# A change to a kernel

A Trainium2 kernel in raw Bass. Each change is traced through the code before it is run; then its result is given, and at the end why.

## The inputs

From the reference program:

~~~python
kernel_name = 'mk_gnn_preln_d2_gnn_r16_b816f7'
~~~

The reference program's inputs, by name, type and shape:

~~~text
x: float32 [6250, 128]
src: int32 [206250]
dst: int32 [206250]
L0_gnn_W_enc: float32 [128, 128]
L0_gnn_b_enc: float32 [128]
L0_gnn_msg_W1: float32 [2, 128, 256]
L0_gnn_msg_b1: float32 [2, 128]
L0_gnn_msg_W2: float32 [2, 128, 128]
L0_gnn_msg_b2: float32 [2, 128]
L0_gnn_upd_W: float32 [2, 128, 256]
L0_gnn_upd_b: float32 [2, 128]
L0_gnn_ln_g: float32 [2, 128]
L0_gnn_ln_b: float32 [2, 128]
L0_gnn_W_out: float32 [128, 128]
L0_gnn_b_out: float32 [128]
L1_gnn_Wl: float32 [3, 128, 128]
L1_gnn_bl: float32 [3, 128]
L1_gnn_Wr: float32 [3, 128, 128]
~~~

## The kernel

This version passes the check below. Parts that the changes do not touch are left out, as marked.

~~~python
from contextlib import ExitStack
import concourse.bass as bass
from concourse import mybir
F32 = mybir.dt.float32
BF16 = mybir.dt.bfloat16
F16 = mybir.dt.float16
I32 = mybir.dt.int32
U8 = mybir.dt.uint8
F32R = mybir.dt.float32r
ALU = mybir.AluOpType
ACT = mybir.ActivationFunctionType
AX = mybir.AxisListType.X
N = 6250
E = 206250
D = 128
P = 125
NT = N // P
ET = E // P
PAIRS = ET // 2
L0 = 2
# ... lines 21 to 24 left out
CP = 2
CROW = CP * D
TOP = 14
LP = 2
STACKED = 96
W = D + 1
CELL = 128
# ... lines 32 to 46 left out
WIDE = 112
SAMPLE = 33
RG = 4
# ... lines 50 to 55 left out
GW = 32
KS = (NT + 3) // 4
# ... lines 58 to 60 left out
BAND = GW // 2
# ... lines 62 to 64 left out
SPAN = [3, 4]
# ... lines 66 to 74 left out
assert NT * P == N and ET * P == E and NT % 2 == 0 and ET % 2 == 0
# ... lines 76 to 84 left out
TB = 10
NB_LOOPS = NT // TB
assert NB_LOOPS * TB == NT and TB % 2 == 0 and TB % PB == 0
DUOS = NT // 2
PER = TB // 2
# ... lines 90 to 92 left out
        self.eng, self.sem, self.base, self.k, self.i, self.per = eng, sem, 0, 0, None, 0
# ... lines 94 to 101 left out
    def last(self):
        self.after(self.now())
    def enter(self, i, per):
        self.base, self.k, self.i, self.per = self.base + self.k, 0, i, per
    def leave(self, times):
        assert self.k == self.per, (self.k, self.per)
        self.base, self.k, self.i = self.base + times * self.per, 0, None
def build(nc, x, src, dst, W_enc, b_enc, msg_W1, msg_b1, msg_W2, msg_b2, upd_W, upd_b, ln_g, ln_b,
          W_out, b_out, Wl, bl, Wr, out):
    with ExitStack() as ctx:
        def sb(name, shape, dt=F32):
            return ctx.enter_context(nc.sbuf_tensor(name, shape, dt))
        def sem(name):
# ... lines 115 to 121 stand in the diff
        slots_dram = [nc.dram_tensor(f"slots_turned_{n}", [NT + 2, KS, RG * CELL], dt, kind="Internal").ap() for n, dt in (("from", F16), ("to", U8))]
        regroup_dram = nc.dram_tensor("slots_regrouped", [128, 2, RG, NT * KS], BF16, kind="Internal").ap()
        stack_dram = nc.dram_tensor("rows_stacked", [RG * GW, NT, CROW], F16, kind="Internal").ap()
        Hf = sb("Hf", [128, (NT + 1) * D])
        Hs = Hf[0:P, :].rearrange("p (t d) -> p t d", d=D)
        H = Hs[:, 1:NT + 1, :]
        AGGf = sb("AGGf", [128, (NT + 1) * W])
        AGGs = AGGf[0:P, :].rearrange("p (t d) -> p t d", d=W)
        AGG = AGGs[:, 1:NT + 1, :]
        selfs = sb("selfs", [128, NT + 1])
        half = NT * ROW // 2
        tab_at = (nc.sbuf_base + 31) // 32 * 32
        tabf = sb("tabf", [128, 2 * half])
# ... lines 135 to 140 stand in the diff
        regroup = tabf[:, half:half + RG * (NT + 1) * KS].bitcast(BF16).rearrange("p (a j t k) -> p a j t k", a=2, j=RG, k=KS)
        AGG1 = tabf[0:P, 0:NT * W].rearrange("p (t d) -> p t d", d=W)
        GSUM = [tabf[0:P, u * NT * D:(u + 1) * NT * D].rearrange("p (t d) -> p t d", d=D) for u in range(2)]
        HT = Hf.rearrange("p (t d) -> p t d", d=D)[:, 1:NT + 1, 0:P]
        X = tabf[0:P, NT * 2 * D:NT * 3 * D].rearrange("p (t d) -> p t d", d=D)
        XT = tabf[:, NT * 2 * D:NT * 3 * D].rearrange("p (t d) -> p t d", d=D)[:, :, 0:P]
        wT = sb("wT", [D, NW, D])
        wM = sb("wM", [D, L0, D])
        bias = sb("bias", [P, NB, D])
        cols = sb("cols", [D, NC])
        cupd = sb("cupd", [P, D])
        b2upd = sb("b2upd", [P, L0, D])
        abias = sb("abias", [P, L0, 2, D])
        ident = sb("ident", [128, 128])
        before = sb("before", [P, P])
# ... lines 156 to 173 left out
        ident_h = sb("ident_h", [128, 128], F16)
# ... lines 175 to 183 left out
        zrow = sb("zrow", [P, W])
        to_slots = sb("to_slots", [128, RG, NT + 1, KS], BF16)
        row32 = sb("row32", [CP * GW, 1])
# ... lines 187 to 206 left out
        def carver(memory, words):
            at = [0]
            def carve(shape, dt=F32):
# ... lines 210 to 212 left out
                size = (n + 1) // 2 if dt in (BF16, F16) else n
# ... lines 214 to 221 left out
        carve = carver(tabf[:, 0:(NW + L0) * D], (NW + L0) * D)
# ... lines 223 to 250 left out
        rows = carve([P, 2, 2, CP, D], F16)
        part = carve([P, 2, 2, D])
# ... lines 253 to 255 left out
        toN = [carve([P, n * RG * CELL], F16) for n in SPAN]
        toB = [carve([STACKED, n * RG * CELL], F16) for n in SPAN]
        toE = [carve([128, n, RG, GW]) for n in SPAN]
        cur = carve([STACKED, 2, RG, D], F16)
        ovrows = carve([128, CP, D], F16)
        carve = carver(arena[:, STAGE_WORDS:], arena_words - STAGE_WORDS)
        slist = [[None, None], [None, None]]
        for n in range(2):
            slist[0][n] = [carve([128, 4 * RG * CELL], F16), carve([CP * GW, RG * CELL]).bitcast(U8)]
        msgs = carve([128, CELL_RING, RG, W + 1])
        carve = carver(tabf[:, NT * 2 * D:2 * half], 2 * half - NT * 2 * D)
        stack_in = [carve([CP * GW, RG, D], F16) for _ in range(2)]
        for n in range(2):
            slist[1][n] = [carve([128, 4 * RG * CELL], F16), carve([CP * GW, RG * CELL]).bitcast(U8)]
        carve = carver(arena, arena_words)
        oneE = carve([128, MARKS, max(MARKED) * GROUP, 2, 126], BF16)
        cells = carve([128, RING, GROUP, 126], F16)
        curS2 = carve([128, 2 * NT, 2, 2], BF16)
        kept = [arena[:, STAGE_WORDS + n * kept_words:STAGE_WORDS + (n + 1) * kept_words].bitcast(F16) for n in range(KEPT_BUFFERS)]
        carve = carver(Hf, NT * D)
# ... lines 276 to 284 left out
        carve = carver(tabf[:, (NW + L0) * D:half], half - (NW + L0) * D)
        from_slots = carve([128, RG, NT, KS], BF16)
        ovint = carve([128, RG, PAIRED], I32)
        carve = carver(Hf, NT * D)
# ... lines 289 to 330 left out
        STb = carve([TURNED, 2, 2, CELL], F16)
# ... lines 332 to 348 left out
        s_const = sem("constants_ready")
# ... lines 350 to 409 left out
        o_nless = sem("sort_starts_and_fill_summed")
        o_lo = sem("sort_starts_ready")
        o_win = sem("sort_windows_loaded")
        o_read = sem("sort_window_read")
        o_cell = sem("sort_cells_ready")
        o_tot = sem("sort_totals_ready")
        o_totc = sem("sort_totals_copied")
        o_rank = sem("sort_ranks_ready")
        o_rkc = sem("sort_ranks_copied")
        o_prod = sem("sort_ranks_picked")
        o_s = sem("sort_source_tiles_ready")
        o_kj = sem("sort_slot_starts_ready")
        o_pool = sem("sort_gpsimd_step")
# ... lines 423 to 429 stand in the diff
        o_turn = sem("sort_slots_turned")
        o_ST = sem("sort_turned_copied")
        o_store = [sem(f"sort_slots_stored{u}") for u in range(2)]
        o_dve = sem("sort_vector_step")
        o_flag = sem("sort_overflow_fill_and_flag_ready")
        f_stack = [sem(f"cells_stack_stored{c}") for c in range(3)]
        f_stk = [sem(f"cells_tile_rows_loaded{w}") for w in range(2)]
        f_table = sem("cells_source_rows_stored")
        f_list = [[sem(f"cells_slot_list_loaded{w}_{n}") for n in range(2)] for w in range(2)]
        f_cur = [sem(f"cells_tile_rows_copied{n}") for n in range(2)]
        f_one = sem("cells_count_column_set")
        f_toN = sem("cells_node_onehots_ready")
        f_toE = sem("cells_slot_onehots_ready")
# ... lines 443 to 449 left out
        h_rows = sem("linear_rows_stored")
# ... lines 451 to 467 left out
        def rows_of_x(dram, sbuf):
            by_row = dram.rearrange("(t p) d -> p t d", p=P)
            return [(by_row[a:b], sbuf[a:b]) for a, b in ((0, WIDE), (WIDE, P))]
# ... lines 471 to 474 left out
        def hold(eng, name, s, value):
            eng.wait_ge(s, value)
            eng.sem_inc(gate[name], 1)
# ... lines 478 to 483 left out
        def edge_sp(sp, k, miss):
            with sp.If(miss < 1):
                cells_sp(sp, k) if k < L0 else linear_sp(sp, k - L0)
            with sp.If(miss > 0):
                general_sp(sp, k)
                if k == L0 + L1 - 1:
                    sp.wait_ge(s_agg, L0 + L1)
                    for b in range(1, NB_LOOPS):
                        store_result(sp, slice((b - 1) * TB, b * TB))
# ... lines 493 to 514 left out
        def columns(numbers, width, count):
            a = numbers[:, 0:width].rearrange("p (o n e) -> p o n e", o=1, e=2)
            return a.to_broadcast([128, count, width // 2, 2])
        def along(values, width):
            c = values.shape[1]
            return values.rearrange("p c (o e) -> p c o e", o=1).to_broadcast([128, c, width // 2, 2])
        def twice(a):
            return a.rearrange("p (t o) -> p t o", o=1).to_broadcast([128, BOTH, 2])
        def sort_sp(sp, load_weights):
            def windows(at):
                for u in range(2):
                    for g in range(RG):
                        start = sp.value_load(loi[0:1, at(g, u)], min_val=0, max_val=E - WIN)
                        c = u * COLS + g * RK
                        for n, ends in enumerate((src, dst)):
# ... lines 530 to 532 left out
            for part in range(2):
                sp.wait_ge(o_read, part + 1)
                windows(lambda g, u: slice(g * (NT + 2) + u + 2 * part + 2, g * (NT + 2) + u + 2 * part + 3))
                load_weights(part)
# ... lines 537 to 540 left out
            for n, held in enumerate((from_slots, to_slots)):
                for j in range(RG):
                    sp.dma_start(regroup_dram[:, n, j].rearrange("(g r) e -> r g e", g=RG),
                                 held[j * GW:(j + 1) * GW, :, 0:NT].rearrange("r g t k -> r g (t k)")).then_inc(o_move, 16)
            for g in range(RG):
                sp.dma_start(ovidx[g * GW:(g + 1) * GW], ovint[SPARE_J * GW:(SPARE_J + 1) * GW, g, :]).then_inc(o_move, 16)
        def sort_pool(pool, prepare_weights, scale_weights):
            step = Steps(pool, o_pool)
            def starts(m, v):
# ... lines 550 to 553 left out
                step.did(pool.tensor_scalar(f[0], s_of[:, v], float(GW), 1.0, ALU.mult, ALU.add))
# ... lines 555 to 559 left out
                a = step.did(pool.tensor_scalar(f[1], q[2], float(4 * GW), None, ALU.mult))
# ... lines 561 to 571 left out
        def sort_pe(pe, prepare_weights):
            pe.wait_ge(s_const, 1)
            for c in range(NB_LOOPS):
                pe.wait_ge(o_less, c + 1)
                for t in range(c * TB, (c + 1) * TB):
                    m = pe.matmul(psCount[0:1, 0:RG * (NT + 2)], ones_bf[0:P, 0:1], less[:, t, :], start=t == 0, stop=t == NT - 1)
            m.then_inc(o_nless, 1)
            def ranks(n, u, starting=False):
# ... lines 580 to 587 left out
                for g in range(RG):
# ... lines 589 to 592 left out
                    for part in (range(FORE), range(FORE, RK)):
                        for k in part[:-1]:
                            pe.matmul(bk[:, k + 1:part.stop, :], ones_bf[:], cell[:, g, k:k + 1, :].to_broadcast([128, part.stop - 1 - k, NT]),
# ... lines 596 to 598 left out
                    m = pe.matmul(bk[:, FORE:RK, :], ones_bf[:], rtot[:, u, g:g + 1, :].to_broadcast([128, RK - FORE, NT]), start=False, stop=True)
                    if g % 2:
                        m.then_inc(o_rank, 1)
            def overflow(m):
# ... lines 603 to 605 left out
                pe.matmul(at, below_bf[:], otot.rearrange("p (g o) -> p g o", o=1).to_broadcast([128, 2 * RG, RK]), start=True, stop=False)
                pe.matmul(psOver, ones_bf[0:1, :], band[0:1, :], start=False, stop=False)
                for k in range(RK - 1):
                    o = pe.matmul(at[:, :, k + 1:RK], ident_bf[:], beyond[:, :, k:k + 1].to_broadcast([128, 2 * RG, RK - 1 - k]),
# ... lines 610 to 679 left out
        def sort_act(act, prepare_weights):
# ... lines 681 to 703 left out
            def keep_slots(n, u, tile, turned):
# ... lines 705 to 707 left out
                act.copy(to_slots[:, :, tile, :], view[:, :, KW:KW + KS].rearrange("p g (o k) -> p g o k", o=1))
# ... lines 709 to 757 left out
        def sort_dve(dve, input_step):
# ... lines 759 to 762 left out
            grid = [P, TB, RG * (NT + 2)]
            for c in range(NB_LOOPS):
                at = slice(c * TB, (c + 1) * TB)
                dve.tensor_tensor(less[:, at, :], samp[:, at].rearrange("p (t o) -> p t o", o=1).to_broadcast(grid),
                                  starts_at[0:P].rearrange("p g t -> p (g t)").rearrange("p (o e) -> p o e", o=1).to_broadcast(grid), ALU.is_lt
# ... lines 768 to 772 left out
            def find_cells(m, v, tiles):
# ... lines 774 to 780 left out
                b = step.did(dve.tensor_tensor(local.rearrange("p (u c) -> p u c", u=2), to.rearrange("p (u c) -> p u c", u=2),
                                               tilec[:, 0, tiles].rearrange("p (u o) -> p u o", o=1).to_broadcast([128, 2, COLS]), ALU.subtract))
# ... lines 783 to 821 left out
            def place(m, v, starting=False):
                a = step.did(dve.scalar_tensor_tensor(out=keep, in0=rank, scalar=float(GW), in1=others[:, v], op0=ALU.is_lt, op1=ALU.mult))
# ... lines 824 to 846 left out
            def pick_and_find(m, n, v, w, tiles, starting):
# ... lines 848 to 868 left out
                b = step.did(dve.tensor_tensor(local.rearrange("p (u c) -> p u c", u=2), to.rearrange("p (u c) -> p u c", u=2),
                                               tilec[:, 0, tiles].rearrange("p (u o) -> p u o", o=1).to_broadcast([128, 2, COLS]), ALU.subtract))
# ... lines 871 to 890 left out
                p = step.did(dve.scalar_tensor_tensor(out=keep, in0=rank, scalar=float(GW), in1=others[:, v], op0=ALU.is_lt, op1=ALU.mult))
# ... lines 892 to 925 left out
            def find_slots(m, starting=False):
                dve.wait_ge(o_ovr, m + 1)
                a = step.did(dve.scalar_tensor_tensor(out=oslot, in0=psOver, scalar=float(SPARE_J * GW + 1), in1=over, op0=ALU.add, op1=ALU.mult))
# ... lines 929 to 966 left out
            spare = slice(SPARE_J * GW, (SPARE_J + 1) * GW)
            step.did(dve.tensor_scalar(filled, to_slots[:, :, 0:NT].rearrange("p g t k -> p g (t k)"), 0.0, None, ALU.is_gt))
            step.did(dve.tensor_scalar(in_band[:], row1[:], float(SPARE_J * GW + BAND), None, ALU.is_le))
# ... lines 970 to 1027 left out
        def cells_sp(sp, l):
            def lists(kk, w, half, at, free):
                sp.wait_ge(f_toN, free)
                ks = HALVES[kk % 2]
                k0, k1 = ks[3 * half], ks[part_end(kk, half)] + 1
                for a, rows in ((0, 128), (1, CP * GW)):
                    sp.dma_start(slist[w][half][a][0:rows, 0:(k1 - k0) * RG * CELL], slots_dram[a][at, k0:k1, :]
                                 .rearrange("o k e -> o (k e)").to_broadcast([rows, (k1 - k0) * RG * CELL])).then_inc(f_list[w][half], 16)
            def stack(w, at, free):
                sp.wait_ge(f_cur[1], free)
                for c in range(CP):
                    sp.dma_start(stack_in[w][c * GW:(c + 1) * GW], stack_dram[:, at, c * D:(c + 1) * D].rearrange("(g i) o d -> (o i) g d", g=RG)).then_inc(f_stk[w], 16)
            for u in range(2):
                sp.wait_ge(o_store[u], 32 * (SORTS // 2 + 1))
            for w in range(2):
                if w and l == 0:
                    sp.wait_ge(s_h, 1 + NB_LOOPS)
                for half in range(2):
# ... lines 1046 to 1055 stand in the diff
                        stack(w, slice(w, w + 1), 1 + tiles_before(2 * l, False))
            sp.wait_ge(f_stack[1], 32 * (l + 1))
            for h in range(2):
                kk = 2 * l + h
                def ask(i, w):
                    for half in range(2):
                        lists(kk, 1 - w, half, bass.ds(i * 2 + (w + 2), 1), i * 4 + part_done(kk, w - 1, half))
                        if half == 0:
                            stack(1 - w, bass.ds(i * 2 + (w + 1), 1), i * 2 + (1 + tiles_before(kk, False) + w))
                def pair(i):
                    for w in range(2):
                        ask(i, w)
                if h:
                    with sp.Fori(0, NT // 2 - 1) as i:
                        pair(i)
                else:
# ... lines 1072 to 1075 left out
                    with sp.Fori(1, TB * (NB_LOOPS - 1) // 2 - 1) as i:
                        pair(i)
                    sp.wait_ge(f_stack[2], 16 * (l + 1))
                    with sp.Fori(TB * (NB_LOOPS - 1) // 2 - 1, NT // 2 - 1) as i:
                        pair(i)
                for half in range(2):
                    lists(kk, 1, half, slice(NT, NT + 1), part_done(kk, NT - 3, half))
                    if half == 0:
                        stack(1, slice(NT - 1, NT), 1 + tiles_before(kk, False) + NT - 2)
                if h == 0:
                    for half in range(2):
                        lists(kk + 1, 0, half, slice(1, 2), part_done(kk, NT - 2, half))
                        if half == 0:
                            stack(0, slice(0, 1), 1 + tiles_before(kk, False) + NT - 1)
                else:
                    lists(kk, 0, 0, slice(NT, NT + 1), part_done(kk, NT - 2, 0))
                    stack(0, slice(NT - 1, NT), 1 + tiles_before(kk, False) + NT - 1)
# ... lines 1093 to 1101 stand in the diff
            def far_rows(t):
                pool.tensor_copy(ovcur[:, 0:1], ovidx[:, bass.ds(t, 1)]).then_inc(f_ovi, 1)
                hold(pool, "pool", f_ovi, t + (l * PAIRED + 1))
# ... lines 1105 to 1111 stand in the diff
                pool.wait_ge(f_over, i * 16 + (l * PAIRED + 1) * 16)
                pool.sem_inc(f_far, 2)
        def cells_pe(pe, l):
            for h in range(2):
                kk = 2 * l + h
                n, ks = VISIT[h], HALVES[h]
                def gather(i, pos):
                    at, tile = pos % n, pos // n
                    if at in (0, 3):
                        half = part_of(at)
                        pe.wait_ge(f_cur[half], i + (tiles_before(kk, half == 0) + tile + 1 + half))
                        pe.wait_ge(f_toN, i * 2 + part_done(kk, tile, half))
                    pe.wait_ge(f_msg, before_visit(i, kk, pos))
# ... lines 1125 to 1127 left out
                    part = part_of(at)
                    for g in range(RG):
                        here = (at - 3 * part) * RG * CELL + g * CELL
                        for p in range(CP):
                            for j in range(RG):
                                q = j * GW
                                s = 4 * k + j
                                if s < NT:
                                    fr, rows = toN[part][:, here + q:here + q + GW], TABH[:, 0, s, p, :]
                                elif j == SPARE_J:
                                    fr, rows = ident_h[:, g * GW:(g + 1) * GW], ovrows[:, p, :]
                                else:
                                    continue
                                pe.matmul(psCell[b][q:q + GW, g * D:(g + 1) * D], fr, rows, start=g == 0 and p == 0, stop=False,
                                          tile_position=(0, q), skip_group_check=True)
                        for j in range(RG):
                            q = j * GW
                            m = pe.matmul(psCell[b][q:q + GW, g * D:(g + 1) * D], toB[part][:, here + q:here + q + GW], cur[:, part, g, :],
# ... lines 1146 to 1148 left out
                def scatter(i, pos):
# ... lines 1150 to 1155 left out
                    for g in range(RG):
                        q = g * GW
                        m = pe.matmul(psA[half][q:q + GW, 0:W], toE[half][:, pos - 3 * half, g, :], msgs[:, SLOT[pos], g, 0:W], start=first,
                                      stop=pos == part_end(kk, half), tile_position=(0, q), skip_group_check=True)
                    m.then_inc(f_sca, 1)
                pe.wait_ge(f_one, 4 * (l + 1))
# ... lines 1162 to 1168 left out
        def cells_act(act, l):
            def own_rows(half, u, loaded, free):
# ... lines 1171 to 1173 left out
                act.copy(cur[0:CP * GW, half], stack_in[u]).then_inc(f_cur[half], 1)
# ... lines 1175 to 1192 left out
        def cells_dve(dve, l):
            for h in range(2):
                kk = 2 * l + h
                n = VISIT[h]
                def by_node(i, w, tile, half):
# ... lines 1198 to 1203 left out
                    dve.tensor_scalar(toB[half][0:CP * GW, span], slist[v][half][1][:, span], row32[:], None, ALU.is_equal).then_inc(f_toN, 1)
                def by_slot(i, w, tile, half):
                    count = positions(kk, half)
                    grid = [128, count, RG, GW]
                    at = slice(w + tile, w + tile + 1) if isinstance(i, int) else bass.ds(i * 2 + (w + tile), 1)
                    k0 = HALVES[h][3 * half]
                    dve.wait_ge(f_sca, i * (2 * n) + visit_done(w + tile - 1, kk, part_end(kk, half)))
                    dve.tensor_tensor(toE[half][:, 0:count], col1[:, 0:GW].rearrange("p (o u e) -> p o u e", o=1, u=1).to_broadcast(grid),
                                      to_slots[:, :, at, k0:k0 + count].rearrange("p g o k -> p (o k) g").rearrange("p k (g e) -> p k g e", e=1)
                                      .to_broadcast(grid), ALU.is_equal).then_inc(f_toE, 1)
                def sums(half, at, done, before):
                    hold(dve, "dve", f_sca, done)
                    hold(dve, "dve", f_add[1 - half], before)
                    dve.tensor_tensor(AGGs[:, at, :], AGGs[:, at, :], part_sums(half, 0, W), ALU.add).then_inc(f_add[half], 1)
                if h == 0:
                    dve.wait_ge(m_self, (l + 1) * DUOS)
                    dve.wait_ge(m_low, (l + 1) * DUOS)
# ... lines 1221 to 1226 stand in the diff
                        sums(1, bass.ds(i * 2 + w, 1), i * (2 * n) + visit_done(w - 1, kk, n - 1), i * 2 + (kk * NT + w + 1))
                        by_slot(i, w, 0, 1)
                        by_node(i, w, 1, 0)
                        sums(0, bass.ds(i * 2 + (w + 1), 1), i * (2 * n) + visit_done(w, kk, 2), i * 2 + (kk * (NT + 1) + w + 2))
                        by_slot(i, w, 1, 0)
                sums(1, slice(NT, NT + 1), visit_done(NT - 1, kk, n - 1), (kk + 1) * NT + 1)
            dve.wait_ge(f_add[1], 1 + 2 * (l + 1) * (NT + 1))
            dve.wait_ge(f_add[0], 1 + 2 * (l + 1) * NT)
            dve.sem_inc(s_agg, 1)
        def kept_chunk(i, l, c):
            return i * (UNITS // 2) + ((l - 1) * PAIRED * (UNITS // 2) + c)
        def linear_sp(sp, l):
            if l == 0:
# ... lines 1240 to 1259 left out
            for b in range(NB_LOOPS):
                with sp.Fori(b * PER, (b + 1) * PER) as i:
                    loads(i)
                if b:
                    sp.wait_ge(p_done, (NT + 1) * l + 1 + TB * b)
                    store_result(sp, slice((b - 1) * TB, b * TB))
# ... lines 1266 to 1272 left out
        def linear_pool(pool, l):
            def own_slots(tile, u):
                at = u * NT
                for a in range(2):
                    pool.tensor_copy(curS2[:, at:at + 4 * FULL, a, :].rearrange("p (k j) e -> p k j e", j=RG),
                                     regroup[:, a, :, tile, 0:FULL].rearrange("p j o k -> p k j o").to_broadcast([128, FULL, RG, 2]))
                    o = pool.tensor_copy(curS2[:, at + 4 * FULL:at + NT, a, :], regroup[:, a, 0:2, tile, FULL].to_broadcast([128, 2, 2]))
                o.then_inc(l_own, 1)
            def far_rows(i):
                hold(pool, "pool", l_ovd[1], i + (l * PAIRED + 1))
                pool.tensor_copy(ovcur[:, 0:1], ovidx[:, bass.ds(i, 1)]).then_inc(l_ovi, 1)
                hold(pool, "pool", l_ovi, i + (l * PAIRED + 1))
                pool.indirect_dma_start(ovrow[:], None, rows_dram, bass.IndirectOffsetOnAxis(ap=ovcur[:, 0:1], axis=0)
                                        ).then_inc(l_ovr, 16)
            if l == 0:
                pool.memset(cells[:], 0.0).then_inc(l_clear, 1)
                hold(pool, "pool", l_clear, 1)
                hold(pool, "pool", l_list, 16)
                pool.memset(regroup[:, :, :, NT, :], 0.0).then_inc(l_clear, 1)
                hold(pool, "pool", l_clear, 2)
# ... lines 1293 to 1299 stand in the diff
                    hold(pool, "pool", l_from, marked(i, -1))
                    own_slots(bass.ds(i * 2 + 1, 1), 1)
                    hold(pool, "pool", l_from, marked(i, batch_of(LAST[0])))
                    own_slots(bass.ds(i * 2 + 2, 1), 0)
        def linear_pe(pe, l):
            def count(i, pos):
                b = pos % BODY % RING
                n = batch_of(pos % BODY)
                if pos % BODY == BEGIN[n]:
                    pe.wait_ge(l_from, marked(i, n + BATCH * (pos // BODY)))
                pe.wait_ge(l_Cc, before_it(i, l, pos, RING))
                for c in range(GROUP):
                    at = (pos % BODY - BEGIN[n]) * GROUP + c
                    m = pe.matmul(psMsg[b][0:P, c * P:(c + 1) * P], oneE[:, n % MARKS, at, 0, 0:P], oneE[:, n % MARKS, at, 1, 0:P],
# ... lines 1314 to 1344 left out
            if l:
                pe.wait_ge(s_tab, (l + 1) * NB_LOOPS)
# ... lines 1347 to 1370 left out
        def counts_dve(dve, l):
            def onehots(i, n):
# ... lines 1373 to 1376 left out
                for a, numbers in enumerate((col1, colg)):
# ... lines 1378 to 1432 left out
        def general_sp(sp, k):
            if k < L0:
                sp.wait_ge(m_low, (k + 1) * DUOS)
            else:
                sp.wait_ge(s_tab, (k - L0 + 1) * NB_LOOPS)
            sp.dma_start(srci, src.rearrange("(p t) -> p t", p=P)).then_inc(s_e, 16)
            sp.dma_start(dsti, dst.rearrange("(p t) -> p t", p=P)).then_inc(s_e, 16)
            sp.wait_ge(s_const, 1)
            if k:
                sp.wait_ge(g_back, 32 * k)
            for u in range(2):
                sp.dma_start(sums_dram[u][0:N, :].rearrange("(t p) d -> p t d", p=P),
                             zrow[:].rearrange("p (o d) -> p o d", o=1).to_broadcast([P, NT, W])
                             ).then_inc(g_zero, 16)
            if k < L0:
                for n in range(2):
# ... lines 1449 to 1455 stand in the diff
            for u, to in enumerate((AGG, AGG1) if k < L0 else GSUM):
                sp.dma_start(to, sums_dram[u][0:N, 0:to.shape[2]].rearrange("(t p) d -> p t d", p=P)).then_inc(g_back, 16)
        def general_pool(pool, k):
            hold(pool, "pool", s_e, 32 * (k + 1))
            pool.memset(msg[:, :, D:W], 1.0)
            hold(pool, "pool", g_zero, 32 * (k + 1 + min(k + 1, L0)) + 16 * max(k + 1 - L0, 0))
            for u in range(2):
                pool.dma_start(sums_dram[u][N:N + P, :], zrow[:]).then_inc(g_add[k // 2][u], 16)
            tables = 2 if k < L0 else 1
            done = 2 * PAIRS * k + 2
            with pool.Fori(0, PAIRS) as i:
                hold(pool, "pool", g_msg, i * 2 + done)
                hold(pool, "pool", g_widx, i * 2 + done)
# ... lines 1469 to 1472 left out
                for u in range(2):
                    if k >= L0:
                        pool.indirect_dma_start(part[:, u, 0, :], None, nodes_dram, bass.IndirectOffsetOnAxis(ap=sidx[:, u:u + 1], axis=0)
# ... lines 1476 to 1523 left out
        def block_of(c):
            return slice(c * TB, (c + 1) * TB)
# ... lines 1526 to 1583 left out
        def high_act(act, l, q):
            act.wait_ge(m_raw, l * DUOS + q + 1)
            act.copy(TABH[:, :, duo(q), 0, :], raws[:, q % 3].rearrange("p t n d -> p n t d")).then_inc(m_hi, 1)
# ... lines 1587 to 1596 left out
        def first_act(act):
            act.wait_ge(o_move, 48 * RG)
            act.wait_ge(s_h, 1 + NB_LOOPS)
# ... lines 1600 to 1641 left out
        def norm_at(l, second, c):
            if l + 1 < L0:
                return l * NB_LOOPS + c
            order = sorted([(c * PER + PER - 1, 0, c) for c in range(NB_LOOPS)] + [(c * PER + PER - 1 + MULT, 1, c) for c in range(NB_LOOPS)])
            return l * NB_LOOPS + [o[1:] for o in order].index((second, c))
# ... lines 1647 to 1663 left out
        def split_dve(dve, l, p):
            if 0 <= p - MULT < DUOS:
# ... lines 1666 to 1670 left out
                dve.tensor_tensor(raws[:, q % 3].rearrange("p t n d -> p t (n d)"), psAB[q % 2][0:P, :].rearrange("p (t e) -> p t e", t=2),
                                  abias[:, l:l + 1].rearrange("p o n d -> p o (n d)").to_broadcast([P, 2, 2 * D]), ALU.add).then_inc(m_raw, 1)
# ... lines 1673 to 1739 left out
        def low_pool(pool, l, q):
            hold(pool, "pool", m_hi, l * DUOS + q + 1)
            pool.tensor_tensor(TABH[:, :, duo(q), 1, :], raws[:, q % 3].rearrange("p t n d -> p n t d"), TABH[:, :, duo(q), 0, :], ALU.subtract
                               ).then_inc(m_low, 1)
        def first_pool(pool):
            hold(pool, "pool", o_ST, SORTS)
            for c in range(NB_LOOPS):
# ... lines 1747 to 1749 left out
        def between_pool(pool, l):
            last = l + 1 == L0
            def bias_rows(q):
# ... lines 1753 to 1758 left out
                pool.tensor_tensor(spread[:, q % 3], spread[:, q % 3], bias[:, B_UPD + l:B_UPD + l + 1, :].to_broadcast([P, 2, D]), ALU.add
# ... lines 1760 to 1762 left out
            for q in range(3):
                bias_rows(q)
            for p in range(DUOS + LOW):
                q = p - PER
                if last and q == 0:
                    hold(pool, "pool", s_x, 64)
                if last and 0 <= q < DUOS:
                    pool.tensor_tensor(X[:, duo(q), :], X[:, duo(q), :], bias[:, B_OUT:B_OUT + 1, :].to_broadcast([P, 2, D]), ALU.add).then_inc(m_low, 1)
                if p + 3 < DUOS:
                    bias_rows(p + 3)
                if not last and 0 <= p - LOW < DUOS:
                    low_pool(pool, l + 1, p - LOW)
            if last:
# ... lines 1776 to 1783 stand in the diff
            if l:
                pe.wait_ge(s_agg, L0 + l)
            else:
                pe.wait_ge(s_lin, 1)
                pe.wait_ge(m_aTc, L0 * DUOS)
                pe.wait_ge(m_zs, L0 * DUOS)
                pe.wait_ge(m_h, L0 * DUOS)
            weights = wT[:, LIN_L + l:LIN_R + l + 1:LIN_R - LIN_L, :]
            for p in range(DUOS + 1):
                if p < DUOS:
                    if l == 0:
                        pe.wait_ge(m_self, L0 * DUOS + p + 1)
                    reused(pe, p_copy, linear_at(l, p - 2))
# ... lines 1797 to 1807 left out
        def product(q, part):
            return psO[q % 4][0:P, :].rearrange("p (t n d) -> p t n d", t=2, n=2)[:, :, part, :]
        def input_act(act, l):
            if l == 0:
                act.wait_ge(l_list, 16)
            for p in range(DUOS + 4):
# ... lines 1814 to 1819 left out
                if 0 <= q < DUOS:
                    act.wait_ge(p_rows, linear_at(l, q))
                    act.copy((TABR if l else TABL)[:, duo(q), 0, :], H[:, duo(q), :]).then_inc(m_hi, 1)
# ... lines 1823 to 1827 left out
        def input_dve(dve, l):
            for p in range(DUOS + 2):
                if p < DUOS:
                    dve.wait_ge(p_prod, linear_at(l, p))
                    dve.tensor_copy(H[:, duo(p), :], product(p, 0)).then_inc(p_rows, 1)
                    if l == L1 - 1:
                        if p == 0:
                            dve.wait_ge(p_in, NB_LOOPS)
                        dve.tensor_tensor(AGG[:, duo(p), 0:D], product(p, 1), X[:, duo(p), :], ALU.add).then_inc(p_root, 1)
                    else:
                        dve.tensor_tensor(AGG[:, duo(p), 0:D], product(p, 1), bias[:, B_LIN + l:B_LIN + l + 1, :].to_broadcast([P, 2, D]), ALU.add
                                          ).then_inc(p_root, 1)
                q = p - 2
                if 0 <= q < DUOS:
# ... lines 1842 to 1844 left out
                    low = dve.tensor_tensor(table[:, duo(q), 1, :], H[:, duo(q), :], high, ALU.subtract)
                    if q % PER == PER - 1:
                        low.then_inc(s_tab, 1)
        def input_pool(pool, l):
            if l == 1:
                for c in range(NB_LOOPS):
                    pool.tensor_tensor(X[:, block_of(c), :], X[:, block_of(c), :], bias[:, B_LIN + 2:B_LIN + 3, :].to_broadcast([P, TB, D]), ALU.add
                                       ).then_inc(p_in, 1)
        def general_dve(dve, step, k):
            tables = 2 if k < L0 else 1
            done = 2 * PAIRS * k + 2
            with dve.Fori(0, PAIRS) as i:
# ... lines 1857 to 1881 left out
                for u in range(2):
                    dve.wait_ge(rows_got(k)[u], i * (16 * tables) + (16 * tables + (16 * PAIRS if k == L0 + 1 else 0)))
                    if k >= L0:
                        dve.tensor_copy(msg[:, u, 0:D], part[:, u, 0, :]).then_inc(g_msg, 1)
                        continue
                    r = rows[:, u]
                    now[u] = step.did(dve.tensor_tensor(part[:, u], r[:, :, 0, :], r[:, :, 1, :], ALU.add))
                if k < L0:
                    for u in range(2):
                        dve.wait_ge(g_dve, now[u])
                        now[u] = step.did(dve.tensor_tensor(part[:, u, 0, :], part[:, u, 0, :], part[:, u, 1, :], ALU.add))
                    for u in range(2):
                        dve.wait_ge(g_dve, now[u])
                        dve.tensor_scalar(msg[:, u, 0:D], part[:, u, 0, :], 0.0, None, ALU.max).then_inc(g_msg, 1)
# ... lines 1896 to 1902 left out
            a = step.did(dve.tensor_tensor(GSUM[0], GSUM[0], (invdegs0 if k == L0 else invdegs)[:, 1:NT + 1].rearrange("p (t o) -> p t o", o=1).to_broadcast([P, NT, D]), ALU.mult))
# ... lines 1904 to 1907 left out
        def _(sp):
# ... lines 1909 to 1914 left out
                          (wnat[:, MSG + 2 * l + 1, :], msg_W1[l, :, D:2 * D]),
                          (wnat[:, UPD_H + l, :], upd_W[l, :, 0:D]),
                          (wnat[:, UPD_M + l, :], upd_W[l, :, D:2 * D]),
                          (wnat[:, NW + l, :], msg_W2[l])]
            for l in range(L1):
                loads += [(wnat[:, LIN_L + l, :], Wl[l]), (wnat[:, LIN_R + l, :], Wr[l])]
            columns_of = [v[l] for v in (msg_b2, ln_g, ln_b) for l in range(L0)] + [b_enc]
            for k, b in enumerate(columns_of):
                loads.append((cols[:, k:k + 1], b.rearrange("(d o) -> d o", o=1)))
            rows_of = [v[l] for v in (msg_b1, upd_b) for l in range(L0)] + [b_out] + [bl[l] for l in range(L1)]
            for k, b in enumerate(rows_of):
                loads.append((bias[:, k, :], b.rearrange("(o d) -> o d", o=1).to_broadcast([P, D])))
            assert len(loads) == LOADS
# ... lines 1928 to 1940 stand in the diff
            sp.wait_ge(s_agg, L0)
            for fr, to in rows_of_x(x, X):
                sp.dma_start(to, fr).then_inc(s_x, 16)
            sp.wait_ge(o_move, 48 * RG)
            sp.dma_start(regroup[:, :, :, 0:NT, :].rearrange("p a j t k -> p (a j) (t k)"), regroup_dram.rearrange("p a j e -> p (a j) e")
                         ).then_inc(l_list, 16)
            for k in range(L0, L0 + L1):
                edge_sp(sp, k, miss)
            sp.wait_ge(s_agg, L0 + L1)
            store_result(sp, slice(NT - TB, NT))
            sp.wait_ge(s_out, 32 * NB_LOOPS)
        @block.gpsimd
        def _(pool):
            pool.memset(ones[:], 1.0).then_inc(s_pset, 1)
            pool.memset(ident[:], 0.0).then_inc(s_pset, 1)
            pool.memset(zrow[:], 0.0).then_inc(s_pset, 1)
# ... lines 1957 to 1961 left out
            pool.iota(junki, pattern=[[0, 1]], base=N, channel_multiplier=1).then_inc(s_pset, 1)
# ... lines 1963 to 1967 left out
            for g in range(RG):
                for all_of, value in ((group0, float(g * GW)), (group1, float(min(GW, P - g * GW)))):
# ... lines 1970 to 1974 left out
            for g in range(RG):
                pool.tensor_scalar(starts_at[:, g, :], tilei[:, 0, :], float(g * GW), None, ALU.add).then_inc(s_pset, 1)
# ... lines 1977 to 1986 left out
            pool.wait_ge(s_pset, CONSTANTS)
            pool.sem_inc(s_const, 1)
            for empty in (g_msg, g_widx, g_same, g_cp, g_sum, l_agg):
                pool.sem_inc(empty, 2)
            for empty in (l_from, l_C, l_Cc, l_sum):
                pool.sem_inc(empty, BODY)
            for empty in (f_toN, f_toE, f_gat, f_msg, f_sca):
                pool.sem_inc(empty, LEAD)
            for empty in f_add + l_ovd + f_cur[1:]:
                pool.sem_inc(empty, 1)
            pool.sem_inc(o_store[1], 32)
            for stored in l_keep:
                pool.sem_inc(stored, 16)
# ... lines 2000 to 2007 stand in the diff
                    pool.tensor_scalar(b2rep[:, l, :], ones[:, 0:P], cols[:, c:c + 1], None, ALU.mult).then_inc(s_b2, 1)
                hold(pool, "pool", s_wTc, NW)
                for l in range(L0):
                    pool.tensor_tensor(wT[:, UPD_H + l, :], wT[:, UPD_H + l, :], ident[:], ALU.add).then_inc(s_pset, 1)
                pool.tensor_copy(abias[:, 1, 1, :], bias[:, B_1 + 1, :])
                hold(pool, "pool", s_wTc, NW + 2 * L0 + 4)
                pool.tensor_tensor(abias[:, 0, 1, :], abias[:, 0, 1, :], bias[:, B_1, :], ALU.add).then_inc(s_pset, 1)
                pool.tensor_tensor(bias[:, B_UPD, :], bias[:, B_UPD, :], cupd[:], ALU.add).then_inc(s_pset, 1)
                hold(pool, "pool", s_pset, CONSTANTS + L0 + 2)
            def scale_weights():
                both = wT[:, MSG:MSG + 2 * L0, :]
                pool.tensor_tensor(growth[:, 0:2], cols[:, C_G:C_B + 1:C_B - C_G], cols[:, C_G:C_B + 1:C_B - C_G], ALU.mult).then_inc(s_square, 1)
                pool.tensor_tensor(squares[:, 0:2 * L0], both, both, ALU.mult).then_inc(s_square, 1)
# ... lines 2021 to 2039 left out
                for l in range(L0):
                    w = wT[:, MSG + 2 * l:MSG + 2 * l + 2, :]
                    pool.tensor_tensor(w, w, factor[:, l:l + 1, :].to_broadcast([128, 2, D]), ALU.mult).then_inc(s_scaled, 1)
                    pool.tensor_tensor(abias[:, l], abias[:, l], factor[0:P, l:l + 1, :].to_broadcast([P, 2, D]), ALU.mult).then_inc(s_scaled, 1)
# ... lines 2044 to 2107 left out
        def _(dve):
            step = Steps(dve, s_dve)
            gstep = Steps(dve, g_dve)
            dve.wait_ge(s_const, 1)
            for b in range(CP):
                step.did(dve.tensor_scalar(row32[b * GW:(b + 1) * GW], row1[b * GW:(b + 1) * GW], float(b * GW), None, ALU.subtract))
            for g in range(RG):
                rows = slice(g * GW, (g + 1) * GW)
                step.did(dve.tensor_scalar(colg[rows, :], col1[rows, 0:126], float(g * GW), None, ALU.subtract))
            step.last()
            for g in range(1, RG):
                step.did(dve.memset(colg[g * GW:(g + 1) * GW, g * GW - 1:g * GW], -1.0))
# ... lines 2120 to 2129 left out
            for l in range(L1):
                input_dve(dve, l)
                dve.wait_ge(s_tab, (l + 1) * NB_LOOPS)
# ... lines 2133 to 2136 left out
def kernel(**inputs):
# ... lines 2138 to 2142 left out
    for name in _INS:
        a = np.ascontiguousarray(inputs[name])
        arrays[f"in_{name}"] = a
        args.append(nc.dram_tensor(f"in_{name}", a.shape, mybir.dt.from_np(a.dtype), kind="ExternalInput").ap())
    args.append(nc.dram_tensor("out_0", (N, D), F32, kind="ExternalOutput").ap())
    build(nc, *args)
    return run(nc, [arrays], core_ids=[0]).results[0]["out_0"]
~~~

## The check

Each version is built for the chip and then run in the instruction-level simulator with its race detector on. The run must end, and the outputs must be finite and agree with the reference within bounds. A version can fail by a data race, a semaphore race, a deadlock, NaN or inf, wrong values, a read of memory that it has not written, or a refusal by the build. The simulator fills memory that was never written with NaN and refuses most reads of bytes that still belong to an earlier tile.

## Change 1, to the kernel above

~~~diff
--- before.py
+++ after.py
@@ -115,7 +115,7 @@
             return ctx.enter_context(nc.semaphore(name))
         table_dram = [nc.dram_tensor(f"table_{n}", [N, CROW], F16, kind="Internal").ap() for n in "ab"]
         sums_dram = [nc.dram_tensor(f"sums_{u}", [N + P, W], F32, kind="Internal").ap() for u in range(2)]
-        rows_dram = nc.dram_tensor("rows_of_h", [N, D], F32, kind="Internal").ap()
+        rows_dram = nc.dram_tensor("rows_of_h", [128 * NT, D], F32, kind="Internal").ap()
         nodes_dram = nc.dram_tensor("nodes_of_h", [N, D], F32, kind="Internal").ap()
         far_dram = nc.dram_tensor("rows_far", [N, CROW], F16, kind="Internal").ap()
         cells_dram = nc.dram_tensor("cells_kept", [PAIRED, 128, 2 * NT * 126], F16, kind="Internal").ap()
@@ -135,6 +135,7 @@
         tabr = nc.alloc_sbuf_tensor_at("tabr", [128, NT * 2 * D], F32R, offset=tab_at)
         TABR = tabr[0:P, :].rearrange("p (t c d) -> p t c d", t=NT, c=2)
         TAB = tabf[0:P, :].bitcast(BF16).rearrange("p (n t c d) -> p n t c d", n=2, t=NT, c=PARTS)
+        TABQ = tabf[:, 0:NT * 2 * D].bitcast(F16).rearrange("p (n t e) -> p n t e", n=2, t=NT)
         TABH = tabf[0:P, 0:NT * 2 * D].bitcast(F16).rearrange("p (n t c d) -> p n t c d", n=2, t=NT, c=CP)
         TABL = tabf[0:P, 0:NT * LP * D // 2].bitcast(F16).rearrange("p (t c d) -> p t c d", t=NT, c=LP)
         wnat = tabf[:, 0:(NW + L0) * D].rearrange("p (w d) -> p w d", d=D)
@@ -423,7 +424,7 @@
         o_ov = sem("sort_overflow_marked")
         o_ovr = sem("sort_overflow_ranked")
         o_move = sem("sort_slots_regrouped")
-        f_pad = sem("cells_spare_stack_rows_cleared")
+        f_pad = sem("cells_spare_table_rows_cleared")
         o_slot = sem("sort_slots_ready")
         o_perm = sem("sort_slots_filled")
         o_S = sem("sort_slots_copied")
@@ -1046,10 +1047,11 @@
                     lists(2 * l, w, half, slice(1 + w, 2 + w), LEAD + l * (4 * NT + 1))
             for c in range(NB_LOOPS):
                 sp.wait_ge(m_low, l * DUOS + (c + 1) * PER)
-                sp.dma_start(stack_dram[0:P, c * TB:(c + 1) * TB].rearrange("q t e -> q (t e)"),
-                             TABH[:, 1, c * TB:(c + 1) * TB].rearrange("q t c d -> q (t c d)")).then_inc(f_stack[c // 2], 16)
-                sp.dma_start(far_dram.rearrange("(p t) d -> p t d", p=P)[:, c * TB:(c + 1) * TB, :].rearrange("p t d -> p (t d)"),
-                             TABH[:, 0, c * TB:(c + 1) * TB].rearrange("p t c d -> p (t c d)")).then_inc(f_table, 16)
+                sp.dma_start(stack_dram[:, c * TB:(c + 1) * TB].rearrange("q t e -> q (t e)"),
+                             TABQ[:, 1, c * TB:(c + 1) * TB].rearrange("q t e -> q (t e)")).then_inc(f_stack[c // 2], 16)
+                for a, b in ((0, WIDE), (WIDE, P)):
+                    sp.dma_start(far_dram.rearrange("(p t) d -> p t d", p=P)[a:b, c * TB:(c + 1) * TB, :].rearrange("p t d -> p (t d)"),
+                                 TABH[a:b, 0, c * TB:(c + 1) * TB].rearrange("p t c d -> p (t c d)")).then_inc(f_table, 16)
                 if c == 2:
                     sp.wait_ge(f_stack[0], 32 * (l + 1))
                     for w in range(2):
@@ -1093,9 +1095,6 @@
         def cells_pool(pool, l):
             hold(pool, "pool", m_low, (l + 1) * DUOS)
             hold(pool, "pool", m_self, (l + 1) * DUOS)
-            for n, unused in enumerate((toB[0], toB[1], cur)):
-                pool.memset(unused[CP * GW:STACKED], 0.0).then_inc(f_one, 1)
-                hold(pool, "pool", f_one, l * 4 + (n + 1))
             pool.memset(msgs[:, :, :, D:W], 1.0).then_inc(f_one, 1)
             if l == 0:
                 hold(pool, "pool", o_move, 48 * RG)
@@ -1105,7 +1104,7 @@
                 pool.indirect_dma_start(ovrows.rearrange("p c d -> p (c d)"), None, far_dram,
                                         bass.IndirectOffsetOnAxis(ap=ovcur[:, 0:1], axis=0)).then_inc(f_over, 16)
             kk = 2 * l + 1
-            hold(pool, "pool", f_table, 16 * NB_LOOPS * (l + 1))
+            hold(pool, "pool", f_table, 32 * NB_LOOPS * (l + 1))
             with pool.Fori(0, PAIRED) as i:
                 hold(pool, "pool", f_gat, i * (2 * VISIT[1]) + visit_done(-1, kk, VISIT[1] - 1, 2))
                 far_rows(i)
@@ -1221,6 +1220,9 @@
                     by_node(0, 0, 0, 0)
                 dve.wait_ge(f_toE, LEAD + kk * (2 * NT + 1))
                 by_slot(0, 0, 0, 0)
+                if h == 0:
+                    for unused in (toB[0], cur, toB[1]):
+                        dve.memset(unused[CP * GW:STACKED], 0.0).then_inc(f_one, 1)
                 with dve.Fori(0, NT // 2) as i:
                     for w in range(2):
                         by_node(i, w, 0, 1)
@@ -1293,7 +1295,7 @@
                 pool.tensor_copy(ovto[:], regroup[:, 1, SPARE_J, 0:NT, SPARE]).then_inc(l_clear, 1)
                 hold(pool, "pool", s_tab, (l + 1) * NB_LOOPS)
                 own_slots(slice(0, 1), 0)
-            hold(pool, "pool", h_rows, 32 * NB_LOOPS * (l + 1))
+            hold(pool, "pool", h_rows, 16 * NB_LOOPS * (l + 1))
             with pool.Fori(0, PAIRED) as i:
                 far_rows(i)
                 if l == 0:
@@ -1449,7 +1451,7 @@
                     sp.dma_start(table_dram[n].rearrange("(t p) d -> p t d", p=P),
                                  TABH[:, n].rearrange("p t c d -> p t (c d)")).then_inc(g_zero, 16)
             else:
-                sp.wait_ge(h_rows, 32 * NB_LOOPS * (k + 1 - L0))
+                sp.wait_ge(h_rows, 16 * NB_LOOPS * (k + 1 - L0))
                 sp.dma_start(nodes_dram.rearrange("(t p) d -> p t d", p=P), H).then_inc(g_zero, 16)
             for u in range(2):
                 sp.wait_ge(g_add[k // 2][u], added(k) + 16 * PAIRS)
@@ -1776,8 +1778,8 @@
                 hold(pool, "pool", m_low, (L0 + 1) * DUOS)
         def store_rows(act, c):
             at = slice(c * TB, (c + 1) * TB)
-            for a, b in ((0, WIDE), (WIDE, P)):
-                act.dma_start(rows_dram.rearrange("(p t) d -> p t d", p=P)[a:b, at, :].rearrange("p t d -> p (t d)"), H[a:b, at, :].rearrange("p t d -> p (t d)")).then_inc(h_rows, 16)
+            act.dma_start(rows_dram.rearrange("(p t) d -> p t d", t=NT)[:, at, :].rearrange("p t d -> p (t d)"),
+                          Hf.rearrange("p (t d) -> p t d", d=D)[:, 1:NT + 1, :][:, at, :].rearrange("p t d -> p (t d)")).then_inc(h_rows, 16)
         def linear_at(l, q):
             return l * DUOS + q + 1
         def input_pe(pe, l):
@@ -1928,13 +1930,8 @@
             def load_weights(part):
                 for to, fr in loads[part * LOADS // 2:(part + 1) * LOADS // 2]:
                     sp.dma_start(to, fr).then_inc(s_w, 16)
-                if part == 0:
-                    return
-                sp.wait_ge(s_const, 1)
-                sp.dma_start(stack_dram[P:RG * GW], zrow[0:RG * GW - P, 0:CROW // 2].bitcast(F16).rearrange("q (o d) -> q o d", o=1)
-                             .to_broadcast([RG * GW - P, NT, CROW])).then_inc(f_pad, 16)
             sort_sp(sp, load_weights)
-            sp.wait_ge(f_pad, 16)
+            sp.wait_ge(f_pad, 3)
             miss = load_flag(sp)
             for k in range(L0):
                 edge_sp(sp, k, miss)
@@ -2000,8 +1997,12 @@
             for widened in l_cast:
                 pool.sem_inc(widened, KEPT_BUFFERS)
             pool.sem_inc(l_unit, UNIT_RING)
-            pool.memset(to_slots[:, :, NT, :], 0.0)
-            pool.memset(selfs[:, 0:1], 0.0)
+            pool.memset(to_slots[:, :, NT, :], 0.0).then_inc(f_pad, 1)
+            hold(pool, "pool", f_pad, 1)
+            pool.memset(selfs[:, 0:1], 0.0).then_inc(f_pad, 1)
+            hold(pool, "pool", f_pad, 2)
+            pool.memset(tabf[P // 32 * 32:128, NT * D:NT * 2 * D], 0.0).then_inc(f_pad, 1)
+            hold(pool, "pool", f_pad, 3)
             def prepare_weights():
                 hold(pool, "pool", s_w, 16 * LOADS)
                 for l, c in enumerate([C_B2 + l for l in range(L0)] + [C_ENC]):
~~~

### Trace

1. Hunks in order.
- `rows_dram` grows from `[N, D]` to `[128 * NT, D]`, 6400 rows.
- New view `TABQ`: the words of `TABH`, on all 128 partitions.
- `f_pad` is renamed.
- `cells_sp`: the `stack_dram` store covers 128 rows from `TABQ[:, 1]`; the `far_dram` store is split at `WIDE`, two DMAs on `f_table` per block.
- `cells_pool`: three memsets (`toB[0]`, `toB[1]`, `cur`) and their holds on `f_one` go.
- The `f_table` hold goes from 16 to 32 per block.
- `cells_dve`: the three memsets appear for `h == 0`, each `then_inc(f_one, 1)`.
- `linear_pool`, `general_sp`: `h_rows` waits go from 32 to 16 per block.
- `store_rows`: one DMA from all 128 partitions of `Hf`.
- `load_weights` loses the zeroing of `stack_dram[P:RG * GW]`; SP waits `f_pad >= 3`.
- Pool start: three memsets chained on `f_pad`, the third new, on `tabf[96:128, NT * D:NT * 2 * D]`.

2. `f_table`. NT = 50, NB_LOOPS = 5. Layer 0: c = 0 adds 32, c = 4 brings 160; the hold asks 32·5·1 = 160. Layer 1 ends at 320 and asks 320. Both are full totals. Rows 0:112 and 112:125 together cover `far_dram` as before, and both DMAs stay behind `sp.wait_ge(m_low, l * DUOS + (c + 1) * PER)`.

3. `f_stack`. Still one DMA per c: `f_stack[0]` gets c = 0, 1 (32), `f_stack[1]` c = 2, 3 (32), `f_stack[2]` c = 4 (16), matching the waits `32 * (l + 1)`, `32 * (l + 1)`, `16 * (l + 1)`. Shape: `tabf[:, 0:12800]` as F16 is 25600 elements; n = 2, t = 50 gives e = 256 = CROW, and `RG * GW` = 128 rows. `TABQ[:, 1]` is words 6400:12800, the range `NT * D:NT * 2 * D` of the new memset.

4. `f_pad`. Pool increments to 1, 2, 3 with a hold after each; SP waits for 3, the total, before `edge_sp`. So the memset precedes the first stack store. `P // 32 * 32` = 96, 32 partitions of SBUF, legal for GpSimd. Without the DMA, `stack_dram[125:128]` is now filled per block under `f_stack`, which `stack` already depends on.

5. Do partitions 125:128 of words 6400:12800 stay zero until each stack store? `high_act` and `low_pool` write `TABH`, partitions 0:125, overwriting the zeros on 96:125; pool passes the hold at 3 before anything later, and `high_act` follows `m_raw`, downstream of pool's `prepare_weights`. Among the other tenants of `tabf`: `wnat` ends at `(NW + L0) * D`; `from_slots` and `ovint` lie in `(NW + L0) * D:half`; the carve at `NT * 2 * D` starts at 12800, past the range. `NW` and `ROW` are left out, so whether `from_slots` reaches word 6400 cannot be formed. `from_slots` needs 4·50·13/2 = 1300 words and is written during the sort, after the memset. `AGG1` and `GSUM` use partitions 0:125 and belong to the general path.

6. `h_rows`. One DMA per block: 5·16 = 80 per layer; waits ask 80, 160, 240 for l = 0, 1, 2, each a full total. The callers of `store_rows` are left out. Addressing: `(p t)` with t = 50 gives row p·50 + t, the same rows as p = 125 gave; rows 6250:6400 are new and the gather indices are unchanged.

7. Does `store_rows` read written bytes on `Hf[125:128]`? It reads words (1 + 10c)·128 to (11 + 10c)·128: c = 0 is 128:1408, c = 4 is 5248:6528. `input_dve` writes `H`, partitions 0:125 only. The view `HT = Hf.rearrange(...)[:, 1:NT + 1, 0:P]` spans 128 partitions but columns 0:125 of each tile, leaving columns 125:128 on partitions 125:128. The two `carver(Hf, NT * D)` ranges start at word 0 and end by 6400, so words 6525:6528 (tile 50, columns 125:128) lie outside both `HT` and the carves. No printed line writes them, and the diff adds no memset of `Hf`, unlike `tabf`. A write through the whole `Hf` may stand in omitted lines. On the printed lines this read takes unwritten bytes, no later than c = 4 of the first linear layer; the copied values land in rows that no index reaches.

8. `f_one` count. Before: pool 3 + 1 per layer. After: pool 1, DVE 3, total 4 per layer; `pe.wait_ge(f_one, 4 * (l + 1))` asks 4 for l = 0 (both h) and 8 for l = 1. Could layer 1 increments fill the count of layer 0? Both sets follow `m_low >= (l + 1) * DUOS`, which for l = 1 needs layer 0 finished. So 4 is reached only by all four.

9. Deadlock on the moved memsets? At kk = 0 DVE first runs `by_node(0, 0, 0, 0)`, waits `f_toE >= LEAD + 0`, met by the initial `sem_inc`, then `by_slot(0, 0, 0, 0)` with its `f_sca` wait for visit `-1`. That is the prologue, and visit `-1` comes before every scatter of this layer, so the wait cannot need one. The memsets then issue, and PE's wait on `f_one` clears. The PE lines after that wait are left out.

10. Waits lost with the pool block: `m_low` and `m_self` at `(l + 1) * DUOS`. DVE holds the same two under `if h == 0`, ahead of the memsets. `toB` and `cur` are read by PE in layer 0; the layer 1 memsets follow `s_agg` and the `m_low` chain.

11. Neighbours on DVE. The memsets write partitions 64:96. `by_node` writes `toB[half][0:CP * GW, span]`, partitions 0:64; `act.copy(cur[0:CP * GW, half], ...)` likewise 0:64; `by_slot` writes `toE`, a separate carve. The three memsets hit three separate carves. No bytes overlap, so no wait is needed among them. A memset has no inputs, so the hang described in the Trainium skill, "VectorE: DVE Perf Modes", for two SBUF inputs in different quadrants does not arise from it. PE reads all 96 partitions behind `f_one`. The F16 SBUF start at partition 64 with 32 partitions is legal.

12. Pool after the removal: `memset(msgs[:, :, :, D:W], 1.0)` follows the two holds directly and touches other bytes than the removed memsets.

13. Weighing. Semaphore totals for `f_table`, `f_stack`, `f_pad`, `f_one` and `h_rows` all agree, and the moved memsets are ordered. The stack store on partitions 125:128 is covered by the new memset and `sp.wait_ge(f_pad, 3)`. The one open fault is step 7: `store_rows` widened to 128 partitions of `Hf` with no printed writer of the corner bytes, which is schedule-independent. A lesser possibility is a race between that read and an earlier tenant of `Hf`. If omitted lines fill the corner, the version passes. The printed lines point to a read of unwritten memory in `store_rows`.

Verdict before the run: it reads memory that it has not written, or goes out of bounds (chance of passing: 42 in 100).

### Result

The version read memory that it had not written, or went out of bounds.

~~~text
RuntimeError: Attempt to read data for sbuf tensor Hf (id: 6) accessed memory that's partially uninitialized
~~~

## Trying a fix

Step 7 found this fault. The message's partially uninitialized `Hf` fits the widened `store_rows`, which reads partitions 125:128 where `H` stops at 125. The message names no bytes. A repair must write these partitions before the store; doing so in `input_dve`, duo by duo, also avoids racing the sort's tenants.

~~~diff
--- before.py
+++ after.py
@@ -1832,4 +1832,7 @@
                 if p < DUOS:
                     dve.wait_ge(p_prod, linear_at(l, p))
+                    if l == 0:
+                        dve.memset(Hf[P // 32 * 32:128, D:(NT + 1) * D].rearrange("p (t d) -> p t d", d=D)[:, duo(p), :], 0.0).then_inc(f_pad, 1)
+                        dve.wait_ge(f_pad, 4 + p)
                     dve.tensor_copy(H[:, duo(p), :], product(p, 0)).then_inc(p_rows, 1)
                     if l == L1 - 1:
~~~

Each memset fills partitions 96:128 of one duo, behind the same `p_prod` wait as the copy that then overwrites 96:125. The wait for `4 + p` keeps those two writes apart, and `p_rows` follows both. Pool's three increments precede DVE's, so SP's wait for 3 stays sound. The remaining risk is a left-out reader of `HT` on partitions 125:128, or a second fault hidden in the widened store. Chance of passing: 80 in 100.

The patched version passed the check.

The run confirms that `store_rows` may keep its 128-partition read once `input_dve` writes the added partitions. The zeros go only to rows that no gather reads, so by the code the patch quiets the check and changes no result; the patched version was not run on a chip. It adds 25 memsets and 25 waits on `f_pad` to DVE; no run tested whether each wait is needed. The repair need not write these partitions, as the try says it must: narrowing both sides of the DMA in `store_rows` to partitions 0:125 would also remove the read. That this placement "avoids racing the sort's tenants" rests partly on left-out lines.

## Why change 1 failed

The message shows the simulator's rule at work: every SBUF byte that a `dma_start` reads must have been written, even if the copy is never used. Before the change, `store_rows` took its source from `H`, cut from `Hf[0:P, :]`, so it read only the partitions that `input_dve` writes.

By the code only the checker objects: the stale bytes go to rows 6250:6400, which no gather index reaches. A chip was not run.

The trace in hindsight. Step 7 decided it, with the right cause; its ranges 128:1408, 5248:6528 and 6525:6528 recount correctly.

The result settles step 7's doubt: the omitted lines do not fill all that the widened DMA reads. Which block fails first stays unnamed. The patched version keeps every line of the change, so the doubts of step 5 (`from_slots` reaching word 6400) and step 9 (PE lines after the `f_one` wait) close in the simulator only; both rested on left-out lines. Step 6's 240 for l = 2 assumed an unprinted `L1`. The lesser race on `Hf` in step 13 did not show: the patched version keeps that read and passed, but its memsets now write those bytes first, so the run does not test the read against the earlier tenants alone.

To carry over. When a DMA source is widened from a 125-partition view to all 128 partitions of a tensor, find a writer for the added partitions over every column read, for each tensor so widened. Here the change gave `tabf` a memset and `Hf` none.
